# A change to a kernel

A Trainium2 kernel in raw Bass for eight cores. Each change is traced through the code before it is run; then its result is given, and at the end why.

## The inputs

From the reference program:

~~~python
kernel_name = 'mk_dlrm_tower_d1_rec_r8_9814b5'
~~~

The reference program's inputs, by name, type and shape, before any split over the cores:

~~~text
dense_ctx: float32 [2048, 16]
ids: int32 [2048, 40]
tbl_0: float32 [12500, 32]
tbl_1: float32 [1250, 32]
tbl_2: float32 [1000, 32]
tbl_3: float32 [12500, 32]
tbl_4: float32 [125000, 32]
tbl_5: float32 [125000, 32]
tbl_6: float32 [1000, 32]
tbl_7: float32 [125000, 32]
tbl_8: float32 [1250, 32]
tbl_9: float32 [1000, 32]
tbl_10: float32 [12500, 32]
tbl_11: float32 [1250, 32]
tbl_12: float32 [125000, 32]
tbl_13: float32 [12500, 32]
tbl_14: float32 [1250, 32]
tbl_15: float32 [1000, 32]
tbl_16: float32 [12500, 32]
tbl_17: float32 [12500, 32]
tbl_18: float32 [125000, 32]
tbl_19: float32 [12500, 32]
tbl_20: float32 [125000, 32]
tbl_21: float32 [1000, 32]
tbl_22: float32 [1000, 32]
tbl_23: float32 [1000, 32]
tbl_24: float32 [12500, 32]
tbl_25: float32 [12500, 32]
tbl_26: float32 [12500, 32]
tbl_27: float32 [1250, 32]
tbl_28: float32 [1000, 32]
tbl_29: float32 [1000, 32]
tbl_30: float32 [1000, 32]
tbl_31: float32 [12500, 32]
tbl_32: float32 [1000, 32]
tbl_33: float32 [1250, 32]
tbl_34: float32 [12500, 32]
tbl_35: float32 [1000, 32]
tbl_36: float32 [1000, 32]
tbl_37: float32 [1250, 32]
tbl_38: float32 [1000, 32]
tbl_39: float32 [12500, 32]
W_top1: float32 [796, 512]
b_top1: float32 [512]
W_top2: float32 [512, 256]
b_top2: float32 [256]
W_top3: float32 [256, 1]
L0_rec_W: float32 [780, 32, 32]
~~~

## The kernel

This version passes the check below. Lines that stand in the diff are not repeated here, as marked.

~~~python
import math
from contextlib import ExitStack
import numpy as np
import concourse.bass as bass
from concourse import mybir
from concourse.alu_op_type import AluOpType as ALU
F32 = mybir.dt.float32
I32 = mybir.dt.int32
ACT = mybir.ActivationFunctionType
CORES = 8
P = 128
FIELDS = 40
DIM = 32
PER = P // DIM
GROUPS = FIELDS // PER
BATCH = 2048
ROWS = BATCH // CORES
BT = ROWS // P
# ... lines 19 to 25 stand in the diff
SMALL = (2, 6, 9, 15, 21, 22, 23, 28, 29, 30, 32, 35, 36, 38, 1, 8, 11, 14, 27, 33)[:PER * HOT_GROUPS]
SMALL_ROWS = (1000,) * 14 + (1250,) * 6
HOT = len(SMALL)
GROUP_ROWS = [max(SMALL_ROWS[PER * g:PER * (g + 1)]) for g in range(HOT_GROUPS)]
CHUNKS = [-(-rows // P) for rows in GROUP_ROWS]
CHUNK_AT = [sum(CHUNKS[:g]) for g in range(HOT_GROUPS + 1)]
CHUNK_OF = [(g, c) for g in range(HOT_GROUPS) for c in range(CHUNKS[g])]
CHUNK_COLS = PER * DIM
TABLE_AT = [CHUNK_COLS * at for at in CHUNK_AT]
COLD = tuple(f for f in range(FIELDS) if f not in SMALL)
ORDER = [0] * FIELDS
for _i, _n in enumerate(HOT_AT):
    ORDER[PER * _n:PER * (_n + 1)] = SMALL[PER * _i:PER * (_i + 1)]
for _i, _n in enumerate(COLD_AT):
    ORDER[PER * _n:PER * (_n + 1)] = COLD[PER * _i:PER * (_i + 1)]
DIAGONAL = (((0, (1, 2)), (1, (3,))), ((2, (1, 3)), (3, (0,))))
TILES = 4
def all_units():
    halves = [(n, h) for n in range(GROUPS) for h in range(n)]
    at = [[] for _ in range(GROUPS)]
    waiting, diagonals = [], []
    for n in range(GROUPS):
        waiting += [(m, h) for m, h in halves if m == n]
        while len(waiting) > 1:
            two = sorted((waiting.pop(0), waiting.pop(0)), key=lambda x: x[1])
            at[n] += [("quad", two, 0), ("quad", two, 1)]
        if n % 2:
            diagonals.append(("diagonal", n - 1))
        if len(diagonals) == 2:
            at[n] += diagonals
            diagonals = []
    at[GROUPS - 1] += diagonals + [("half", half) for half in waiting]
    return at
# ... lines 59 to 74 stand in the diff
    if _u[0] == "quad":
        FIRST_COL.append(_cols if _u[2] == 0 else FIRST_COL[-1])
        _cols += 2 * P if _u[2] == 1 else 0
    else:
# ... lines 79 to 85 stand in the diff
    unit, out = UNIT_LIST[u], []
    for j in range(TILES):
        i, k = divmod(j, 2)
        if unit[0] == "quad":
            n, h = unit[1][k]
            q = 2 * unit[2] + i
            out.append((FIRST_COL[u] + P * k, [(q, PER * n + q, h, range(PER))]))
        elif unit[0] == "half":
            n, h = unit[1]
            out.append((FIRST_COL[u] + P * j, [(j, PER * n + j, h, range(PER))]))
        else:
            n = unit[1] + k
            out.append((FIRST_COL[u] + P * j, [(q, PER * n + q, n, places) for q, places in DIAGONAL[i]]))
    return out
def last_group(u):
    unit = UNIT_LIST[u]
# ... lines 102 to 131 stand in the diff
        self.slots = []
        self.free = [0.0] * T_RING
        self.pe, self.dve, self.act = START, 0.0, 0.0
# ... lines 135 to 170 stand in the diff
        self.product_at.append(self.dve)
        return self.dve
    def copied(self, length):
        self.act = max(self.act, self.pe + MATMUL_TO_OTHER) + length
        return self.act
    def could_start(self):
        out = []
# ... lines 178 to 217 stand in the diff
        return first
    def take(self, start, step):
# ... lines 220 to 296 stand in the diff
            return ctx.enter_context(nc.sbuf_tensor(name, shape, dt))
        def ps(name, shape):
# ... lines 299 to 305 stand in the diff
        table = sb("table", [P, TABLE_AT[-1]])
        gathered = sb("gathered", [P, len(COLD_AT), BT, P])
        emb = sb("emb", [P, GROUPS, ROWS])
        w_sb = sb("w_sb", [P, W_COLS])
        prod = sb("prod", [P, PROD_RING, TILES, ROWS])
# ... lines 311 to 317 stand in the diff
        h2 = sb("h2", [P, M2, ROWS])
        y = sb("y_sb", [1, ROWS])
        blank = sb("blank", [P, ROWS])
        blank2 = sb("blank2", [P, 1])
# ... lines 322 to 334 stand in the diff
        table_loaded = [sem(f"table_loaded{g}") for g in range(HOT_GROUPS)]
        dense_loaded = sem("dense_loaded")
        w_loaded = [sem(f"w_loaded{p}") for p in range(PIECES)]
        w1_loaded = sem("w1_loaded")
        w2_loaded = sem("w2_loaded")
# ... lines 340 to 346 stand in the diff
        drained = sem("drained")
# ... lines 348 to 357 stand in the diff
        a2_ready = sem("a2_ready")
        y_ready = sem("y_ready")
        y_copied = sem("y_copied")
        y_stored = sem("y_stored")
# ... lines 362 to 385 stand in the diff
            for i, n in enumerate(COLD_AT):
                for q in range(PER):
                    k = PER * n + q
                    for t in range(BT):
                        pace = GATHER_PACE[BT * (PER * i + q) + t]
                        if pace and pace != GATHER_PACE[BT * (PER * i + q) + t - 1]:
                            pool.wait_ge(p_ready, pace)
                        nc.gpsimd.indirect_dma_start(
                            gathered[:, i, t, DIM * q:DIM * (q + 1)], None, tables[ORDER[k]],
                            bass.IndirectOffsetOnAxis(ap=idx[:, t, k:k + 1], axis=0),
                        ).then_inc(gather_done[i], 16)
                        before = BT * (PER * i + q) + t
                        if before:
                            pool.wait_ge(paused, before)
                        nc.gpsimd.memset(pause[:, :], 0.0).then_inc(paused, 1)
        @block.tensor
# ... lines 402 to 417 stand in the diff
                slot_free(s)
# ... lines 419 to 436 stand in the diff
                q, f = fields[0][:2]
                rows = slice(DIM * q, DIM * (q + 1))
                if UNIT_LIST[u][0] != "quad":
                    rows = slice(P // 2 * (q // 2), P // 2 * (q // 2 + 1))
                return nc.tensor.matmul(t_ps[:, s % T_RING, j, :], w_sb[rows, col:col + P], emb[rows, f // PER, :],
                                        start=True, stop=True)
            def unit_ready(u):
                if u in FIRST_OF_PIECE:
                    pe.wait_ge(w_loaded[PIECE_OF[u]], 16)
                if u in FIRST_OF_GROUP:
                    pe.wait_ge(emb_ready, last_group(u) + 1)
            def fill_two(s, u):
                unit_ready(u)
                unit_ready(u + 1)
                if s[0] >= T_RING and not {SLOTS[i - T_RING][0] for i in s} <= {"unit"}:
                    slot_free(s[0])
                slot_free(s[1])
                if UNIT_LIST[u][0] == "quad":
                    tile(s[0], u, 0)
                    tile(s[0], u, 2)
                    tile(s[1], u + 1, 0)
                    tile(s[1], u + 1, 2)
                    tile(s[0], u, 1)
                    tile(s[0], u, 3).then_inc(t_ready, 1)
                    tile(s[1], u + 1, 1)
                    tile(s[1], u + 1, 3).then_inc(t_ready, 1)
                else:
                    for i in range(2):
                        tile(s[i], u + i, 0)
                        tile(s[i], u + i, 2)
# ... lines 467 to 522 stand in the diff
                        if k == M1 - 1:
                            last.then_inc(h2_ready, 1)
                for k in range(M2):
                    pe.wait_ge(a2_ready, k + 1)
# ... lines 527 to 532 stand in the diff
                elif step == "look_up":
# ... lines 534 to 569 stand in the diff
                    done = nc.scalar.activation(h2[:, m, :], t_ps[:, s2 % T_RING, 2 * m, :], ACT.Relu,
                                                bias=b2_sb[:, m:m + 1])
                    done._wait_ge(h2_ready, m + 1)
                    done.then_inc(a2_ready, 1)
                done = nc.scalar.copy(y[0:1, :], t_ps[0:1, s3 % T_RING, 0, :])
                done._wait_ge(y_ready, 1)
                done.then_inc(y_copied, 1)
                act.wait_ge(y_copied, 1)
# ... lines 578 to 591 stand in the diff
        @block.vector
        def _(dve):
# ... lines 594 to 606 stand in the diff
                                 (prod[:, u % PROD_RING, :, :], t_ps[:, s % T_RING, :, :]))
                if unit[0] == "quad":
                    h, g = (x[1] for x in unit[1])
                    second = emb[:, h:g + 1:max(g - h, 1), :].unsqueeze(1)
                elif unit[0] == "half":
                    second = emb[:, unit[1][1]:unit[1][1] + 1, :].unsqueeze(1)
                else:
                    second = emb[:, unit[1]:unit[1] + 2, :].unsqueeze(1)
# ... lines 615 to 639 stand in the diff
def pair_number(i, j):
    return i * FIELDS - i * (i + 1) // 2 + (j - i - 1)
def pair_of(first, second):
    return pair_number(min(first, second), max(first, second)), first > second
def build(shapes):
    nc = bass.Bass("TRN2", target_bir_lowering=False)
    aps = {k: nc.dram_tensor(k, shape, mybir.dt.from_np(dtype), kind="ExternalInput").ap()
           for k, (shape, dtype) in shapes.items()}
    out = nc.dram_tensor("y", (1, ROWS), F32, kind="ExternalOutput").ap()
    tower(nc, aps["ids"], aps["hot_ids"], aps["consts"], aps["hot_tables"], aps["dense_w"],
          {f: aps[f"tbl_{f}"] for f in COLD}, aps["weights"], aps["w1"], aps["w2"], out)
    return nc
def kernel(**inputs):
    from concourse.bass_utils import run_bass_kernel_spmd
    a = {k: np.asarray(v) for k, v in inputs.items()}
    pairs = a["L0_rec_W"]
    turned = pairs.transpose(0, 2, 1)
    weights = np.zeros((PER, DIM, W_COLS // DIM, DIM), np.float32)
    w1 = np.zeros((P, ZBLOCKS, H1), np.float32)
    for u in range(UNITS):
        for j, (col, fields) in enumerate(tile_pairs(u)):
            block, row = z_place(u, j)
            for q, field, h, places in fields:
                for p in places:
                    k, is_turned = pair_of(ORDER[field], ORDER[PER * h + p])
                    weights[q, :, col // DIM + p, :] = turned[k] if is_turned else pairs[k]
                    w1[row + p, block] = a["W_top1"][k]
    consts = np.zeros((P, CONSTS), np.float32)
    consts[np.arange(P), IDENT + np.arange(P)] = 1.0
# ... lines 669 to 675 stand in the diff
    hot_tables = np.zeros((P, TABLE_AT[-1]), np.float32)
    for i, f in enumerate(SMALL):
        g, q = divmod(i, PER)
        rows = np.zeros((CHUNKS[g] * P, DIM), np.float32)
        rows[:SMALL_ROWS[i]] = a[f"tbl_{f}"]
        for c in range(CHUNKS[g]):
            col = TABLE_AT[g] + CHUNK_COLS * c + DIM * q
            hot_tables[:, col:col + DIM] = rows[P * c:P * (c + 1)]
    shared = {
        "weights": weights.reshape(P, W_COLS),
        "w1": w1,
        "consts": consts,
        "hot_tables": hot_tables,
        "w2": np.ascontiguousarray(a["W_top2"].reshape(M1, P, H2).transpose(1, 0, 2)),
# ... lines 690 to 696 stand in the diff
    dense_w = [np.concatenate([dense_t[c], a["W_top1"][-DENSE:]], axis=1) for c in range(CORES)]
    maps = [{**shared, "ids": np.ascontiguousarray(ids[c]), "hot_ids": np.ascontiguousarray(hot_ids[c]),
             "dense_w": np.ascontiguousarray(dense_w[c])}
            for c in range(CORES)]
    nc = build({k: (v.shape, v.dtype) for k, v in maps[0].items()})
    r = run_bass_kernel_spmd(nc, maps, core_ids=list(range(CORES)))
    return np.concatenate([r.results[c]["y"].reshape(ROWS, 1) for c in range(CORES)])
~~~

## The check

Each version is built for the chip and then run in the instruction-level simulator with its race detector on. The run must end, and the outputs must be finite and agree with the reference within bounds. A version can fail by a data race, a semaphore race, a deadlock, NaN or inf, wrong values, a read of memory that it has not written, or a refusal by the build. The simulator fills memory that was never written with NaN and refuses most reads of bytes that still belong to an earlier tile.

## Change 1, to the kernel above

~~~diff
--- before.py
+++ after.py
@@ -19,7 +19,7 @@
 DENSE = 16
 H1, H2 = 512, 256
 M1, M2 = H1 // P, H2 // P
-KIND = "HHHGHGGHGG"
+KIND = "HHHGHGGGGG"
 HOT_AT = [n for n in range(GROUPS) if KIND[n] == "H"]
 COLD_AT = [n for n in range(GROUPS) if KIND[n] == "G"]
 HOT_GROUPS = len(HOT_AT)
@@ -59,16 +59,12 @@
 UNITS_AT = all_units()
 UNIT_LIST = [u for us in UNITS_AT for u in us]
 UNITS = len(UNIT_LIST)
-TWO_BLOCKS = 2 * P // (TILES * PER)
-LAST = UNITS // TWO_BLOCKS * TWO_BLOCKS
-ZBLOCKS = 2 * (UNITS // TWO_BLOCKS) + 1
-SELS = P // (4 * PER)
-assert UNITS - LAST == 2
+SELS = P // (TILES * PER)
+BLOCK_STARTS = [*range(0, UNITS, SELS)]
+BLOCK_ENDS = [*BLOCK_STARTS[1:], UNITS]
+ZBLOCKS = len(BLOCK_STARTS)
 def z_place(u, j):
-    if u >= LAST:
-        return ZBLOCKS - 1, DIM * j + PER * (u - LAST)
-    r = u % TWO_BLOCKS
-    return 2 * (u // TWO_BLOCKS) + j % 2, DIM * (2 * (r % 2) + j // 2) + PER * (r // 2)
+    return u // SELS, DIM * j + PER * (u % SELS)
 FIRST_COL = []
 _cols = 0
 for _u in UNIT_LIST:
@@ -79,7 +75,8 @@
         FIRST_COL.append(_cols)
         _cols += TILES * P
 W_COLS = _cols
-PIECES = 3
+PIECE_GROUPS = (3, 6, 7, 9)
+PIECES = len(PIECE_GROUPS)
 def end_col(u):
     return FIRST_COL[u] + (2 if UNIT_LIST[u][0] == "quad" else TILES) * P
 def tile_pairs(u):
@@ -102,30 +99,46 @@
     if unit[0] == "quad":
         return max(n for n, _ in unit[1])
     return unit[1][0] if unit[0] == "half" else unit[1] + 1
-PIECE_ENDS = []
-for _p in range(PIECES):
-    _want = W_COLS * (_p + 1) // PIECES
-    PIECE_ENDS.append(min((end_col(u) for u in range(UNITS) if end_col(u) >= _want), default=W_COLS))
-PIECE_ENDS[-1] = W_COLS
+PIECE_ENDS = [max(end_col(u) for u in range(UNITS) if last_group(u) <= n) for n in PIECE_GROUPS]
 PIECE_OF = [min(p for p in range(PIECES) if PIECE_ENDS[p] >= end_col(u)) for u in range(UNITS)]
 T_RING = 3
 PROD_RING = 6
 HOT_RING = 8
-WARM = 7
+WARM = 8
 PAUSE = 240
-EARLY, LATE = (0, 1), (2, 3)
-MIDDLE = 4
-HOT_IDS_AT = (12, 18, 26, 33, 80)
-TABLES_AT = (17, 23, 31, 39, 86)
-WEIGHTS_AT = (52, 70, 98)
-LAYER1_AT = 105
-GATHER_AT, GATHER_EVERY = 24, 4.3
-GATHER_BEHIND = 18
+QUARTERS = (0, 2, 1, 3)
+Z_BANK, TURN_BANK = 0, 1
+IDS_BYTES, TABLE_BYTES, CONST_BYTES = 4 * P * PER * ROWS, 4 * P * P, 4 * P * 400
+FIRST_LOAD, BYTES_EACH = 9.3, 115e3
+GATHER_BEHIND = 17
+GATHER_FIRST, GATHER_EACH, GATHER_LANDS = 15, 3.45, 10
 START = 15
 FILL, FILL_HALVES, DRAIN, TURN, MATMUL, CHANGE = 2.5, 4.6, 2.35, 1.5, 1.0, 0.45
 MATMUL_TO_OTHER, TO_MATMUL = 0.3, 0.45
 LAYER1_ROOM = 1.0
-ONE_HOT, PRODUCT, COPY, COPY2 = 1.7, 2.75, 1.1, 1.6
+FILL_DELAY = 0.6
+LENGTHS = {"look_up": 0.0, "turn": TURN, "drain_units": DRAIN}
+ONE_HOT, ONE_HOT_ACT, PRODUCT, COPY = 1.95, 4.8, 2.75, 1.1
+def load_order():
+    loads = [("first", 0, 4 * P * FIRST)]
+    for g in range(HOT_GROUPS):
+        if g == 3:
+            loads.append(("weights", 0, 4 * P * PIECE_ENDS[0]))
+        loads.append(("hot_ids", g, IDS_BYTES))
+        loads.append(("table", g, TABLE_BYTES * CHUNKS[g]))
+        if g == 0:
+            loads.append(("consts", 0, CONST_BYTES))
+    loads += [("weights", 1, 4 * P * (PIECE_ENDS[1] - PIECE_ENDS[0])), ("dense", 0, 4 * DENSE * (ROWS + H1)),
+              ("weights", 2, 4 * P * (PIECE_ENDS[2] - PIECE_ENDS[1])), ("w1", 0, 4 * P * ZBLOCKS * H1),
+              ("weights", 3, 4 * P * (PIECE_ENDS[3] - PIECE_ENDS[2])), ("w2", 0, 4 * P * M1 * H2)]
+    return loads
+FIRST = BT * FIELDS + max(CHUNKS) + 1
+LOADS = load_order()
+LANDS = {}
+_bytes = 0
+for _what, _i, _n in LOADS:
+    _bytes += _n
+    LANDS[_what, _i] = FIRST_LOAD + _bytes / BYTES_EACH
 class Plan:
     def __init__(self):
         self.order = [("warm",)]
@@ -135,36 +148,48 @@
         self.emb = []
         self.one_hots = []
         self.looked_up = []
+        self.gathers = []
         self.unit = 0
         self.undrained = []
         self.product_at = []
         self.z_at = {}
         self.z_free = 0.0
-        self.middle_out = None
-        layer1 = [("middle", k, m) for k in ("dense", *range(MIDDLE)) for m in LATE]
-        layer1 += [("early", k, m) for k in ("dense", *range(ZBLOCKS - 1)) for m in EARLY]
-        layer1 += [("late", k, m) for k in ("middle", *range(MIDDLE, ZBLOCKS - 1)) for m in LATE]
-        layer1 += [(kind, ZBLOCKS - 1, m) for kind, ms in (("early", EARLY), ("late", LATE)) for m in ms]
-        self.layer1 = layer1
+        self.turn_free = 0.0
+        self.layer1 = {m: ["dense", *range(ZBLOCKS)] for m in QUARTERS}
     def slot(self, *what):
         self.slots.append(what)
         return len(self.slots) - 1
     def slot_at(self, ahead=0):
         return max(self.free[(len(self.slots) + i) % T_RING] for i in range(ahead + 1))
+    def next_one_hot(self):
+        ready = LANDS["hot_ids", CHUNK_OF[len(self.one_hots)][0]]
+        k = len(self.one_hots) - HOT_RING
+        if k >= 0:
+            if k >= len(self.looked_up):
+                return None
+            ready = max(ready, self.looked_up[k])
+        return min((max(self.dve, ready) + ONE_HOT, "dve"), (max(self.act, ready) + ONE_HOT_ACT, "act"))
     def one_hots_before(self, time, want=math.inf):
         while len(self.one_hots) < min(CHUNK_AT[-1], want):
-            k = len(self.one_hots)
-            g, c = CHUNK_OF[k]
-            start = max(self.dve, HOT_IDS_AT[g])
-            if k >= HOT_RING:
-                if k - HOT_RING >= len(self.looked_up):
-                    return
-                start = max(start, self.looked_up[k - HOT_RING])
-            if start + ONE_HOT > time:
+            made = self.next_one_hot()
+            if made is None or made[0] > time:
                 return
-            self.dve = start + ONE_HOT
-            self.one_hots.append(self.dve)
-            self.order.append(("one_hot", g, c))
+            if made[1] == "dve":
+                self.dve = made[0]
+            else:
+                self.act = made[0]
+            self.order.append(("one_hot", made[1], *CHUNK_OF[len(self.one_hots)]))
+            self.one_hots.append(made)
+    def gathered_at(self, i):
+        for j in range(len(self.gathers), BT * PER * (i + 1)):
+            time = self.gathers[-1] + GATHER_EACH if j else GATHER_FIRST
+            pace = gather_pace(j)
+            if pace > len(self.product_at):
+                return math.inf
+            if pace:
+                time = max(time, self.product_at[pace - 1] + MATMUL_TO_OTHER)
+            self.gathers.append(time)
+        return self.gathers[BT * PER * (i + 1) - 1] + GATHER_LANDS
     def product(self, s):
         self.dve = max(self.dve, self.pe + MATMUL_TO_OTHER) + PRODUCT
         self.free[s % T_RING] = self.dve
@@ -178,40 +203,47 @@
         n = len(self.emb)
         if n < GROUPS and KIND[n] == "H":
             g = HOT_AT.index(n)
-            made = len(self.one_hots)
-            rest = max(self.dve, HOT_IDS_AT[g]) + ONE_HOT * (CHUNK_AT[g + 1] - made)
-            ready = [self.one_hots[k] if k < made else rest for k in range(CHUNK_AT[g], CHUNK_AT[g + 1])]
-            out.append((max(self.slot_at(), TABLES_AT[g], ready[-1] - len(ready) + 1), 1, ("look_up", n, g)))
+            ends = [x[0] for x in self.one_hots[CHUNK_AT[g]:CHUNK_AT[g + 1]]]
+            rest = CHUNK_AT[g + 1] - max(CHUNK_AT[g], len(self.one_hots))
+            if rest:
+                each = ONE_HOT * ONE_HOT_ACT / (ONE_HOT + ONE_HOT_ACT)
+                ends.append(max(min(self.dve, self.act), LANDS["hot_ids", g]) + ONE_HOT + each * (rest - 1))
+            ready = max(ends) - MATMUL * CHUNKS[g] + 1
+            out.append((max(self.slot_at(), LANDS["table", g], ready), 1, ("look_up", n, g)))
         elif n < GROUPS:
-            i = COLD_AT.index(n)
-            out.append((max(self.slot_at(), GATHER_AT + GATHER_EVERY * BT * PER * (i + 1)), 1, ("turn", n)))
+            out.append((max(self.turn_free, self.gathered_at(COLD_AT.index(n))), 1, ("turn", n)))
         u = self.unit
-        if u < UNITS and max(last_group(u), last_group(u + 1)) < n and len(self.undrained) < 2:
+        if u < UNITS and max(last_group(u), last_group(u + 1)) < n and len(self.undrained) < PROD_RING // 2:
             out.append((max(self.slot_at(1), self.emb[last_group(u)], self.emb[last_group(u + 1)],
-                            WEIGHTS_AT[PIECE_OF[u + 1]]), 0, ("fill_two", u)))
+                            LANDS["weights", PIECE_OF[u + 1]]), 0, ("fill_two", u)))
         if self.undrained:
             u, ready = self.undrained[0]
-            out.append((ready if u % TWO_BLOCKS else max(ready, self.z_free), 2, ("drain_units", u)))
-        ready = self.layer1_ready(u)
-        if ready is not None:
-            out.append((ready, 3, ("layer1",)))
+            out.append((max(ready, self.z_free), 2, ("drain_units", u)))
+        out.append((self.next_layer1()[0], 3, ("layer1",)))
         return [(max(self.pe, ready + TO_MATMUL), rank, step) for ready, rank, step in out if ready < math.inf]
-    def layer1_ready(self, u):
-        if not self.layer1:
-            return None
-        kind, k, m = self.layer1[0]
-        if kind == "early" and k == "dense":
-            return max(LAYER1_AT, self.middle_out)
+    def next_layer1(self):
+        return min(((self.piece_ready(ks[0], m), i, m) for i, (m, ks) in enumerate(self.layer1.items()) if ks),
+                   default=(math.inf, 0, 0))
+    def piece_ready(self, k, m):
         if k == "dense":
-            return LAYER1_AT
-        if k == "middle":
-            return self.slot_at() if u == UNITS else None
-        return self.z_at.get(k)
+            ready = max(LANDS["w1", 0], LANDS["dense", 0])
+        else:
+            ready = max(self.z_at.get(k, math.inf), LANDS["w1", 0])
+        if m == 3:
+            if self.unit < UNITS:
+                return math.inf
+            return ready if ("late",) in self.slots else max(ready, self.slot_at())
+        if m == 2 and len(self.emb) < GROUPS:
+            return math.inf
+        return max(ready, self.z_free if m == 1 else self.turn_free)
     def choose(self):
         steps = self.could_start()
         if not steps:
             return None
         first = min(steps, key=lambda x: (round(2 * x[0]), x[1]))
+        fill = next((x for x in steps if x[1] == 0), None)
+        if fill and first[1] in (1, 2) and first[0] + LENGTHS[first[2][0]] > fill[0] + FILL_DELAY:
+            return fill
         others = [x for x in steps if x[1] < 3]
         if first[1] == 3 and others and first[0] + LAYER1_ROOM > min(x[0] for x in others):
             first = min(others, key=lambda x: (round(2 * x[0]), x[1]))
@@ -220,77 +252,78 @@
         kind, *a = step
         if kind == "look_up":
             n, g = a
-            s = self.slot("turn", n)
+            s = self.slot("look_up", n)
             self.pe = start + CHANGE
             for k in range(CHUNK_AT[g], CHUNK_AT[g + 1]):
                 self.one_hots_before(math.inf, k + 1)
-                self.pe = max(self.pe, self.one_hots[k] + TO_MATMUL) + MATMUL
+                self.pe = max(self.pe, self.one_hots[k][0] + TO_MATMUL) + MATMUL
                 self.looked_up.append(self.pe + MATMUL_TO_OTHER)
-            self.order += [("look_up", s, g), ("out", s, n)]
+            self.order += [("look_up", s, g), ("looked_up_out", s, n)]
             self.free[s % T_RING] = self.copied(COPY)
             self.emb.append(self.act)
         elif kind == "turn":
-            s = self.slot("turn", a[0])
+            self.one_hots_before(start + TURN)
             self.pe = start + TURN
-            self.free[s % T_RING] = self.copied(COPY)
-            self.emb.append(self.act)
-            self.order += [("turn", s, a[0]), ("out", s, a[0])]
+            self.emb.append(self.copied(COPY))
+            self.turn_free = self.copied(COPY)
+            self.order += [("turn", a[0]), ("turned_out", a[0])]
         elif kind == "fill_two":
             u = a[0]
-            length = FILL if UNIT_LIST[u][0] == "quad" else FILL_HALVES
+            length, second = (FILL, 0.0) if UNIT_LIST[u][0] == "quad" else (FILL_HALVES / 2, FILL_HALVES / 2)
             self.one_hots_before(start + length)
             self.pe = start + length
             s = [self.slot("unit", u), self.slot("unit", u + 1)]
             self.order.append(("fill_two", s, u))
             self.product(s[0])
+            self.pe += second
             self.undrained.append((u, self.product(s[1])))
             self.unit += 2
         elif kind == "drain_units":
             u = self.undrained.pop(0)[0]
             self.pe = start + DRAIN
             self.order.append(("drain_units", u))
-            if (u + 2) % TWO_BLOCKS == 0 or u + 2 == UNITS:
-                blocks = sorted({z_place(u, j)[0] for j in range(TILES)})
-                self.order.append(("zout", blocks))
-                self.z_free = self.copied(COPY2)
-                self.z_at.update({k: self.z_free for k in blocks})
+            if u + 2 in BLOCK_ENDS:
+                self.order.append(("zout", u // SELS))
+                self.z_at[u // SELS] = self.copied(COPY)
+                self.z_free = self.copied(COPY)
         else:
             self.pe = start + CHANGE
             others = [x[0] for x in self.could_start() if x[1] < 3]
-            while (ready := self.layer1_ready(self.unit)) is not None and ready <= self.pe:
+            while self.next_layer1()[0] <= self.pe:
                 if others and self.pe + MATMUL / 2 > min(others):
                     break
-                kind, k, m = self.layer1.pop(0)
+                m = self.next_layer1()[2]
+                if m == 3 and ("late",) not in self.slots:
+                    self.slot("late")
                 self.pe += MATMUL
-                if (k, m) == ("middle", LATE[0]):
-                    self.slot("late")
-                self.order.append(("layer1", kind, k, m))
-                if (kind, k, m) == ("middle", MIDDLE - 1, LATE[-1]):
-                    self.order.append(("middle_out",))
-                    self.middle_out = self.copied(COPY2)
+                self.order.append(("layer1", self.layer1[m].pop(0), m))
+def gather_pace(j):
+    first = next(u for u in range(UNITS) if last_group(u) >= COLD_AT[j // (BT * PER)])
+    return max(0, min(first, j - GATHER_BEHIND))
 def steps():
     plan = Plan()
     while (step := plan.choose()) is not None:
         plan.take(step[0], step[2])
-    assert plan.unit == UNITS and not plan.undrained and not plan.layer1
+    assert plan.unit == UNITS and not plan.undrained and not any(plan.layer1.values())
     plan.order.append(("layers23", plan.slot("layer2"), plan.slot("layer3")))
     return plan.order, plan.slots, [what for what in plan.slots if what[0] == "unit"], plan.product_at
 ORDERED, SLOTS, PRODUCTS, PRODUCT_AT = steps()
 assert PRODUCTS == [("unit", u) for u in range(UNITS)]
 SLOT_OF = [SLOTS.index(what) for what in PRODUCTS]
-ZOUTS = [x[1] for x in ORDERED if x[0] == "zout"]
-ZOUT_OF = {k: i for i, ks in enumerate(ZOUTS) for k in ks}
-assert [x[2] for x in ORDERED if x[0] == "out"] == list(range(GROUPS))
+assert [x[1] for x in ORDERED if x[0] == "zout"] == list(range(ZBLOCKS))
+assert [x[-1] for x in ORDERED if x[0] in ("looked_up_out", "turned_out")] == list(range(GROUPS))
 FIRST_OF_GROUP = [u for u in range(UNITS) if last_group(u) > max([last_group(v) for v in range(u)], default=-1)]
 LATE_SLOT = SLOTS.index(("late",))
-_layer1 = [x[1:] for x in ORDERED if x[0] == "layer1" and x[2] not in ("dense", "middle")]
-FIRST_OF_Z = [x for i, x in enumerate(_layer1) if ZOUT_OF[x[1]] not in [ZOUT_OF[y[1]] for y in _layer1[:i]]]
+_layer1 = [x[1:] for x in ORDERED if x[0] == "layer1"]
+FIRST_OF_Z = [next(x for x in _layer1 if x[0] == k) for k in range(ZBLOCKS)]
+FIRST_OF_QUARTER = [next(x for x in _layer1 if x[1] == m) for m in range(M1)]
+LAST_OF_QUARTER = [[x for x in _layer1 if x[1] == m][-1] for m in range(M1)]
+LAST_OF_TURN_BANK = [x for x in _layer1 if x[1] in (0, 2)][-1]
+ONE_HOTS = [x[1] for x in ORDERED if x[0] == "one_hot"]
+assert [x[2:] for x in ORDERED if x[0] == "one_hot"] == CHUNK_OF
+ONE_HOTS_MADE = [ONE_HOTS[:k + 1].count(ONE_HOTS[k]) for k in range(len(ONE_HOTS))]
 FIRST_OF_PIECE = [u for u in range(UNITS) if PIECE_OF[u] not in [PIECE_OF[v] for v in range(u)]]
-GATHER_PACE = []
-for _j in range(BT * PER * len(COLD_AT)):
-    _time = START + GATHER_EVERY * _j - GATHER_BEHIND
-    _first = next(u for u in range(UNITS) if last_group(u) >= COLD_AT[_j // (BT * PER)])
-    GATHER_PACE.append(min(_first, len([t for t in PRODUCT_AT if t <= _time])))
+GATHER_PACE = [gather_pace(j) for j in range(BT * PER * len(COLD_AT))]
 def tower(nc, ids, hot_ids, consts, hot_tables, dense_w, tables, weights, w1, w2, out):
     with ExitStack() as ctx:
         def sb(name, shape, dt=F32):
@@ -299,7 +332,8 @@
             return ctx.enter_context(nc.psum_tensor(name, shape, F32))
         def sem(name):
             return ctx.enter_context(nc.semaphore(name))
-        idx = sb("idx", [P, BT, FIELDS], I32)
+        first = sb("first", [P, FIRST], I32)
+        idx = first[:, 0:BT * FIELDS].rearrange("p (t f) -> p t f", t=BT)
         hot_idx = sb("hot_idx", [P, HOT_GROUPS, PER * ROWS], I32)
         one_hots = sb("one_hots", [P, HOT_RING, PER, ROWS])
         consts_sb = sb("consts_sb", [P, CONSTS])
@@ -311,7 +345,6 @@
         z = sb("z", [P, ZBLOCKS, ROWS])
         dense_sb = sb("dense_sb", [DENSE, ROWS + H1])
         dense, w1_dense = dense_sb[:, 0:ROWS], dense_sb[:, ROWS:]
-        middle_sb = sb("middle_sb", [P, len(LATE), ROWS])
         w1_sb = sb("w1_sb", [P, ZBLOCKS, H1])
         w2_sb = sb("w2_sb", [P, M1, H2])
         h1 = sb("h1", [P, M1, ROWS])
@@ -322,13 +355,16 @@
         pause = sb("pause", [P, PAUSE])
         ident = consts_sb[:, IDENT:IDENT + P]
         sel = consts_sb[:, SEL:SEL + SELS * DIM].rearrange("p (r m) -> p r m", r=SELS)
-        row_number = consts_sb[:, ROW:ROW + max(CHUNKS)]
+        row_number = first[:, BT * FIELDS:FIRST - 1].bitcast(F32)
+        one = first[:, FIRST - 1:FIRST].bitcast(F32)
         b1_sb = consts_sb[:, B1:B1 + M1]
         b2_sb = consts_sb[:, B2:B2 + M2]
         w3_sb = consts_sb[:, W3:W3 + M2]
         t_ps = ps("t_ps", [P, T_RING, TILES, ROWS])
-        h1_ps = ps("h1_ps", [P, M1 - len(LATE), ROWS])
-        z_ps = ps("z_ps", [P, 2, ROWS])
+        z_bank = ps("z_bank", [P, 2, ROWS])
+        turn_bank = ps("turn_bank", [P, 2, ROWS])
+        z_ps, turn_ps = z_bank[:, 0, :], turn_bank[:, 0, :]
+        h1_ps = [turn_bank[:, 1, :], z_bank[:, 1, :], turn_bank[:, 0, :], t_ps[:, LATE_SLOT % T_RING, 0, :]]
         idx_loaded = sem("idx_loaded")
         hot_loaded = [sem(f"hot_loaded{g}") for g in range(HOT_GROUPS)]
         consts_loaded = sem("consts_loaded")
@@ -340,7 +376,9 @@
         gather_done = [sem(f"gather_done{i}") for i in range(len(COLD_AT))]
         paused = sem("paused")
         blank_ready = sem("blank_ready")
-        hot_ready = sem("hot_ready")
+        dve_hot_ready = sem("dve_hot_ready")
+        act_hot_ready = sem("act_hot_ready")
+        act_distance = sem("act_distance")
         hot_used = sem("hot_used")
         t_ready = sem("t_ready")
         p_ready = sem("p_ready")
@@ -348,10 +386,10 @@
         turned = sem("turned")
         emb_ready = sem("emb_ready")
         z_out = sem("z_out")
-        middle_ready = sem("middle_ready")
-        middle_out = sem("middle_out")
+        z_free = sem("z_free")
+        turn_free = sem("turn_free")
         h1_ready = sem("h1_ready")
-        late_ready = sem("late_ready")
+        h1_dve_ready = sem("h1_dve_ready")
         b1_ready = sem("b1_ready")
         a1_ready = sem("a1_ready")
         h2_ready = sem("h2_ready")
@@ -362,24 +400,27 @@
         block = ctx.enter_context(nc.Block())
         @block.sync
         def _(sp):
-            def load_hot(g):
-                own = slice(TABLE_AT[g], TABLE_AT[g + 1])
-                sp.dma_start(hot_idx[:, g, :], hot_ids[g:g + 1, :].broadcast_to([P, PER * ROWS])).then_inc(hot_loaded[g], 16)
-                if g == 0:
+            def load(what, i):
+                own = slice(TABLE_AT[i], TABLE_AT[min(i + 1, HOT_GROUPS)]) if what == "table" else None
+                if what == "first":
+                    sp.dma_start(first[:, :], ids).then_inc(idx_loaded, 16)
+                elif what == "hot_ids":
+                    sp.dma_start(hot_idx[:, i, :], hot_ids[i:i + 1, :].broadcast_to([P, PER * ROWS])).then_inc(hot_loaded[i], 16)
+                elif what == "table":
+                    sp.dma_start(table[:, own], hot_tables[:, own]).then_inc(table_loaded[i], 16)
+                elif what == "consts":
                     sp.dma_start(consts_sb[:, :], consts).then_inc(consts_loaded, 16)
-                sp.dma_start(table[:, own], hot_tables[:, own]).then_inc(table_loaded[g], 16)
-            def load_weights(p):
-                first = PIECE_ENDS[p - 1] if p else 0
-                sp.dma_start(w_sb[:, first:PIECE_ENDS[p]], weights[:, first:PIECE_ENDS[p]]).then_inc(w_loaded[p], 16)
-            sp.dma_start(idx[:, :, :], ids).then_inc(idx_loaded, 16)
-            for g in range(HOT_GROUPS):
-                load_hot(g)
-            load_weights(0)
-            load_weights(1)
-            sp.dma_start(dense_sb[:, :], dense_w).then_inc(dense_loaded, 16)
-            sp.dma_start(w1_sb[:, :, :], w1).then_inc(w1_loaded, 16)
-            load_weights(2)
-            sp.dma_start(w2_sb[:, :, :], w2).then_inc(w2_loaded, 16)
+                elif what == "weights":
+                    first_col = PIECE_ENDS[i - 1] if i else 0
+                    sp.dma_start(w_sb[:, first_col:PIECE_ENDS[i]], weights[:, first_col:PIECE_ENDS[i]]).then_inc(w_loaded[i], 16)
+                elif what == "dense":
+                    sp.dma_start(dense_sb[:, :], dense_w).then_inc(dense_loaded, 16)
+                elif what == "w1":
+                    sp.dma_start(w1_sb[:, :, :], w1).then_inc(w1_loaded, 16)
+                else:
+                    sp.dma_start(w2_sb[:, :, :], w2).then_inc(w2_loaded, 16)
+            for what, i, _ in LOADS:
+                load(what, i)
         @block.gpsimd
         def _(pool):
             pool.wait_ge(idx_loaded, 16)
@@ -402,16 +443,15 @@
         def _(pe):
             def warm():
                 pe.wait_ge(blank_ready, 1)
-                for _ in range(WARM):
-                    nc.tensor.matmul(z_ps[:, 0, :], blank[:, 0:P], blank[:, :], start=True, stop=True)
+                for _ in range(WARM // 4):
+                    for half in (z_ps, h1_ps[1], turn_ps, h1_ps[0]):
+                        nc.tensor.matmul(half, blank[:, 0:P], blank[:, :], start=True, stop=True)
             def slot_free(s):
                 if s < T_RING:
                     return
                 what = SLOTS[s - T_RING]
-                if what[0] == "turn":
+                if what[0] == "look_up":
                     pe.wait_ge(emb_ready, what[1] + 1)
-                elif what[0] == "middle":
-                    pe.wait_ge(middle_out, 1)
                 else:
                     pe.wait_ge(p_ready, what[1] + 1)
             def look_up(s, g):
@@ -419,18 +459,22 @@
                 pe.wait_ge(table_loaded[g], 16)
                 for c in range(CHUNKS[g]):
                     k = CHUNK_AT[g] + c
-                    pe.wait_ge(hot_ready, k + 1)
+                    pe.wait_ge(dve_hot_ready if ONE_HOTS[k] == "dve" else act_hot_ready, ONE_HOTS_MADE[k])
                     for q in range(PER):
                         col = TABLE_AT[g] + CHUNK_COLS * c + DIM * q
                         last = nc.tensor.matmul(t_ps[DIM * q:DIM * (q + 1), s % T_RING, 0, :], table[:, col:col + DIM],
                                                 one_hots[:, k % HOT_RING, q, :], start=(c == 0), stop=(c == CHUNKS[g] - 1))
                     last.then_inc(hot_used, 1)
-            def turn(s, n):
+            def turn(n):
                 i = COLD_AT.index(n)
-                slot_free(s)
+                if i == 0:
+                    pe.wait_ge(consts_loaded, 16)
+                else:
+                    pe.wait_ge(turn_free, i)
                 pe.wait_ge(gather_done[i], 16 * PER * BT)
                 for t in range(BT):
-                    last = nc.tensor.transpose(t_ps[:, s % T_RING, 0, P * t:P * (t + 1)], gathered[:, i, t, :], ident)
+                    last = nc.tensor.matmul(turn_ps[:, P * t:P * (t + 1)], gathered[:, i, t, :], ident,
+                                            start=False, stop=True, skip_group_check=True)
                 last.then_inc(turned, 1)
             def tile(s, u, j):
                 col, fields = tile_pairs(u)[j]
@@ -467,56 +511,44 @@
                         tile(s[i], u + i, 1)
                         tile(s[i], u + i, 3).then_inc(t_ready, 1)
             def drain_units(u):
-                if u % TWO_BLOCKS == 0 and u:
-                    pe.wait_ge(z_out, u // TWO_BLOCKS)
+                if u in BLOCK_STARTS and u:
+                    pe.wait_ge(z_free, u // SELS)
                 pe.wait_ge(p_ready, u + 2)
-                if u < LAST:
-                    r = u % TWO_BLOCKS // 2
-                    for c in range(4):
-                        last = nc.tensor.matmul(z_ps[DIM * c:DIM * (c + 1), :, :], sel[:, r, :],
-                                                prod[:, (u + c // 2) % PROD_RING, 2 * (c % 2):2 * (c % 2) + 2, :],
-                                                start=(r == 0), stop=(r == SELS - 1))
-                else:
-                    for r in range(2):
-                        for j in range(TILES):
-                            last = nc.tensor.matmul(z_ps[DIM * j:DIM * (j + 1), 0, :], sel[:, r, :],
-                                                    prod[:, (u + r) % PROD_RING, j, :], start=(r == 0), stop=(r == 1))
+                for i in range(2):
+                    r = (u + i) % SELS
+                    for j in range(TILES):
+                        last = nc.tensor.matmul(z_ps[DIM * j:DIM * (j + 1), :], sel[:, r, :],
+                                                prod[:, (u + i) % PROD_RING, j, :], start=False,
+                                                stop=(u + i + 1 in BLOCK_ENDS), skip_group_check=True)
                 last.then_inc(drained, 1)
-            def layer1(kind, k, m):
-                i = m % len(LATE)
-                into = t_ps[:, LATE_SLOT % T_RING, i, :] if kind == "late" else h1_ps[:, i, :]
-                if (kind, k, i) == ("middle", "dense", 0):
+            def layer1(k, m, turns, blocks_out):
+                if m in (0, 2) and turns:
+                    pe.wait_ge(turn_free, turns)
+                if m == 1 and blocks_out:
+                    pe.wait_ge(z_free, blocks_out)
+                if m == 3 and (k, m) == FIRST_OF_QUARTER[m]:
+                    slot_free(LATE_SLOT)
+                if (k, m) == _layer1[0]:
                     pe.wait_ge(w1_loaded, 16)
                     pe.wait_ge(dense_loaded, 16)
-                if (kind, k, i) == ("early", "dense", 0):
-                    pe.wait_ge(middle_out, 1)
-                if (k, i) == ("middle", 0):
-                    slot_free(LATE_SLOT)
                 if k == "dense":
                     pair = w1_dense[:, P * m:P * (m + 1)], dense
-                elif k == "middle":
-                    pair = ident, middle_sb[:, i, :]
                 else:
                     pair = w1_sb[:, k, P * m:P * (m + 1)], z[:, k, :]
-                    if (kind, k, m) in FIRST_OF_Z:
-                        pe.wait_ge(z_out, ZOUT_OF[k] + 1)
-                done = nc.tensor.matmul(into, *pair, start=(k in ("dense", "middle") and i == 0),
-                                        stop=(k == (MIDDLE if kind == "middle" else ZBLOCKS) - 1), skip_group_check=True)
-                if (kind, k, m) == ("middle", MIDDLE - 1, LATE[-1]):
-                    done.then_inc(middle_ready, 1)
-                elif (kind, k, m) == ("early", ZBLOCKS - 1, EARLY[-1]):
+                    if (k, m) in FIRST_OF_Z:
+                        pe.wait_ge(z_out, k + 1)
+                done = nc.tensor.matmul(h1_ps[m], *pair, start=(m == 3 and (k, m) == FIRST_OF_QUARTER[m]),
+                                        stop=((k, m) == LAST_OF_QUARTER[m]), skip_group_check=True)
+                if (k, m) == LAST_OF_TURN_BANK:
                     done.then_inc(h1_ready, 1)
-                elif (kind, k, m) == ("late", ZBLOCKS - 1, LATE[-1]):
-                    done.then_inc(late_ready, 1)
+                elif m in (1, 3) and (k, m) == LAST_OF_QUARTER[m]:
+                    done.then_inc(h1_dve_ready, 1)
             def layers23(s2, s3):
                 pe.wait_ge(w2_loaded, 16)
                 slot_free(s2)
                 slot_free(s3)
                 for k in range(M1):
-                    if k in LATE:
-                        pe.wait_ge(b1_ready, LATE.index(k) + 1)
-                    else:
-                        pe.wait_ge(a1_ready, k + 1)
+                    pe.wait_ge((a1_ready, b1_ready)[k % 2], k // 2 + 1)
                     for m in range(M2):
                         last = nc.tensor.matmul(t_ps[:, s2 % T_RING, 2 * m, :], w2_sb[:, k, P * m:P * (m + 1)], h1[:, k, :],
                                                 start=(k == 0), stop=(k == M1 - 1))
@@ -527,6 +559,7 @@
                     last = nc.tensor.matmul(t_ps[0:1, s3 % T_RING, 0, :], w3_sb[:, k:k + 1], h2[:, k, :],
                                             start=(k == 0), stop=(k == M2 - 1))
                 last.then_inc(y_ready, 1)
+            blocks_out = turns = 0
             for step, *a in ORDERED:
                 if step == "warm":
                     warm()
@@ -534,36 +567,50 @@
                     look_up(*a)
                 elif step == "turn":
                     turn(*a)
+                    turns += 1
                 elif step == "fill_two":
                     fill_two(*a)
                 elif step == "drain_units":
                     drain_units(*a)
+                elif step == "zout":
+                    blocks_out += 1
                 elif step == "layer1":
-                    layer1(*a)
+                    layer1(*a, turns, blocks_out)
                 elif step == "layers23":
                     layers23(*a)
         @block.scalar
         def _(act):
-            def emb_out(s, n):
+            def looked_up_out(s, n):
                 done = nc.scalar.copy(emb[:, n, :], t_ps[:, s % T_RING, 0, :])
-                if KIND[n] == "H":
-                    done._wait_ge(hot_used, CHUNK_AT[HOT_AT.index(n) + 1])
-                else:
-                    done._wait_ge(turned, COLD_AT.index(n) + 1)
+                done._wait_ge(hot_used, CHUNK_AT[HOT_AT.index(n) + 1])
                 done.then_inc(emb_ready, 1)
-            def zout(blocks):
-                u = TWO_BLOCKS * (blocks[0] // 2 + 1) - 2 if len(blocks) == 2 else LAST
-                n = len(blocks)
-                done = nc.scalar.copy(z[:, blocks[0]:blocks[0] + n, :], z_ps[:, 0:n, :])
-                done._wait_ge(drained, u // 2 + 1)
+            def turned_out(n):
+                done = nc.scalar.copy(emb[:, n, :], turn_ps)
+                done._wait_ge(turned, COLD_AT.index(n) + 1)
+                done.then_inc(emb_ready, 1)
+                act.wait_ge(emb_ready, n + 1)
+                nc.scalar.copy(turn_ps, blank[:, :]).then_inc(turn_free, 1)
+            def one_hot(g, c):
+                k = CHUNK_AT[g] + c
+                here = one_hots[:, k % HOT_RING, :, :].rearrange("p q b -> p (q b)")
+                if c == 0 or "act" not in ONE_HOTS[CHUNK_AT[g]:k]:
+                    act.wait_ge(hot_loaded[g], 16)
+                if k >= HOT_RING:
+                    act.wait_ge(hot_used, k - HOT_RING + 1)
+                nc.scalar.activation(here, hot_idx[:, g, :], ACT.Abs, bias=row_number[:, c:c + 1],
+                                     scale=-1.0).then_inc(act_distance, 1)
+                act.wait_ge(act_distance, ONE_HOTS_MADE[k])
+                nc.scalar.activation(here, here, ACT.Relu, bias=one, scale=-1.0).then_inc(act_hot_ready, 1)
+            def zout(k):
+                done = nc.scalar.copy(z[:, k, :], z_ps)
+                done._wait_ge(drained, BLOCK_ENDS[k] // 2)
                 done.then_inc(z_out, 1)
-            def middle():
-                done = nc.scalar.copy(middle_sb[:, :, :], h1_ps[:, :, :])
-                done._wait_ge(middle_ready, 1)
-                done.then_inc(middle_out, 1)
+                act.wait_ge(z_out, k + 1)
+                nc.scalar.copy(z_ps, blank[:, :]).then_inc(z_free, 1)
             def layers123(s2, s3):
-                for m in EARLY:
-                    done = nc.scalar.activation(h1[:, m, :], h1_ps[:, m, :], ACT.Relu, bias=b1_sb[:, m:m + 1])
+                act.wait_ge(consts_loaded, 16)
+                for m in (0, 2):
+                    done = nc.scalar.activation(h1[:, m, :], h1_ps[m], ACT.Relu, bias=b1_sb[:, m:m + 1])
                     done._wait_ge(h1_ready, 1)
                     done.then_inc(a1_ready, 1)
                 for m in range(M2):
@@ -578,14 +625,16 @@
                 act.dma_start(out, y[0:1, :]).then_inc(y_stored, 16)
             act.wait_ge(blank_ready, 1)
             nc.scalar.activation(blank2[:, :], blank[:, 0:1], ACT.Relu)
-            act.wait_ge(consts_loaded, 16)
+            act.wait_ge(idx_loaded, 16)
             for step, *a in ORDERED:
-                if step == "out":
-                    emb_out(*a)
+                if step == "one_hot" and a[0] == "act":
+                    one_hot(*a[1:])
+                elif step == "looked_up_out":
+                    looked_up_out(*a)
+                elif step == "turned_out":
+                    turned_out(*a)
                 elif step == "zout":
                     zout(*a)
-                elif step == "middle_out":
-                    middle()
                 elif step == "layers23":
                     layers123(*a)
             act.wait_ge(y_stored, 16)
@@ -594,13 +643,13 @@
             def one_hot(g, c):
                 k = CHUNK_AT[g] + c
                 if k == 0:
-                    dve.wait_ge(consts_loaded, 16)
-                if c == 0:
+                    dve.wait_ge(idx_loaded, 16)
+                if c == 0 or "dve" not in ONE_HOTS[CHUNK_AT[g]:k]:
                     dve.wait_ge(hot_loaded[g], 16)
                 if k >= HOT_RING:
                     dve.wait_ge(hot_used, k - HOT_RING + 1)
                 nc.vector.tensor_scalar(one_hots[:, k % HOT_RING, :, :].rearrange("p q b -> p (q b)"), hot_idx[:, g, :],
-                                        row_number[:, c:c + 1], None, ALU.is_equal).then_inc(hot_ready, 1)
+                                        row_number[:, c:c + 1], None, ALU.is_equal).then_inc(dve_hot_ready, 1)
             def product(u):
                 unit, s = UNIT_LIST[u], SLOT_OF[u]
                 result, first = (x.rearrange("p (i k) b -> p i k b", i=2) for x in
@@ -615,25 +664,24 @@
                 done = nc.vector.tensor_tensor(result, first, second.broadcast_to([P, 2, 2, ROWS]), ALU.mult)
                 done._wait_ge(t_ready, u + 1)
                 done.then_inc(p_ready, 1)
-            def layer1_out(s):
-                for i, m in enumerate(LATE):
-                    done = nc.vector.tensor_scalar(h1[:, m, :], t_ps[:, s % T_RING, i, :], b1_sb[:, m:m + 1], 0.0,
-                                                   ALU.add, ALU.max)
-                    done._wait_ge(late_ready, 1)
+            def layer1_out():
+                dve.wait_ge(consts_loaded, 16)
+                for i, m in enumerate((1, 3)):
+                    done = nc.vector.tensor_scalar(h1[:, m, :], h1_ps[m], b1_sb[:, m:m + 1], 0.0, ALU.add, ALU.max)
+                    done._wait_ge(h1_dve_ready, i + 1)
                     done.then_inc(b1_ready, 1)
             nc.vector.memset(blank[:, :], 0.0).then_inc(blank_ready, 1)
             for step, *a in ORDERED:
-                if step == "one_hot":
-                    one_hot(*a)
+                if step == "one_hot" and a[0] == "dve":
+                    one_hot(*a[1:])
                 elif step == "fill_two":
                     product(a[1])
                     product(a[1] + 1)
                 elif step == "layers23":
-                    layer1_out(LATE_SLOT)
+                    layer1_out()
 IDENT = 0
 SEL = IDENT + P
-ROW = SEL + SELS * DIM
-B1 = ROW + max(CHUNKS)
+B1 = SEL + SELS * DIM
 B2 = B1 + M1
 W3 = B2 + M2
 CONSTS = W3 + M2 + 3
@@ -669,7 +717,6 @@
     for r in range(SELS):
         for p in range(PER):
             consts[DIM * p:DIM * (p + 1), SEL + DIM * r + PER * r + p] = 1.0
-    consts[:, ROW:ROW + max(CHUNKS)] = np.arange(P)[:, None] + P * np.arange(max(CHUNKS))
     consts[:, B1:B1 + M1] = a["b_top1"].reshape(M1, P).T
     consts[:, B2:B2 + M2] = a["b_top2"].reshape(M2, P).T
     consts[:, W3:W3 + M2] = a["W_top3"].reshape(M2, P).T
@@ -690,7 +737,10 @@
     }
     for f in COLD:
         shared[f"tbl_{f}"] = np.ascontiguousarray(a[f"tbl_{f}"])
-    ids = a["ids"][:, list(ORDER)].reshape(CORES, BT, P, FIELDS).transpose(0, 2, 1, 3)
+    ids = a["ids"][:, list(ORDER)].reshape(CORES, BT, P, FIELDS).transpose(0, 2, 1, 3).reshape(CORES, P, -1)
+    row_number = np.ones((P, max(CHUNKS) + 1), np.float32)
+    row_number[:, :-1] = np.arange(P)[:, None] + P * np.arange(max(CHUNKS))
+    ids = np.concatenate([ids, np.broadcast_to(row_number.view(np.int32), (CORES, *row_number.shape))], axis=2)
     hot_ids = a["ids"][:, list(SMALL)].reshape(CORES, ROWS, HOT_GROUPS, PER).transpose(0, 2, 3, 1)
     hot_ids = hot_ids.reshape(CORES, HOT_GROUPS, PER * ROWS)
     dense_t = a["dense_ctx"].reshape(CORES, ROWS, DENSE).transpose(0, 2, 1)
~~~

### Trace

1. The diff in order.
 - KIND: 4 hot groups, 6 gathered.
 - `z_place`, BLOCK_STARTS/ENDS: one z block per 8 units.
 - PIECE_GROUPS: four weight pieces.
 - Constants and `load_order`: load order and modelled landing times.
 - Plan: one-hots on DVE or ACT, `turn` without a ring slot, layer 1 as four quarters ordered by `next_layer1`, up to 3 undrained pairs.
 - `gather_pace`: new pacing.
 - Buffers: `first` holds ids, row numbers and a one; `z_bank` and `turn_bank` each hold two halves; `h1_ps` is a list of four halves.
 - Semaphores: `dve_hot_ready`, `act_hot_ready`, `act_distance`, `z_free`, `turn_free`, `h1_dve_ready`.
 - PE: `warm`, `turn`, `drain_units`, `layer1`, `layers23`. ACT: `turned_out`, `one_hot`, `zout`. DVE: `layer1_out`.
 - Host: row numbers move from consts to ids.

2. Counts. There are 45 halves, so 22 quad pairs give 44 units, plus 5 diagonals and 1 half: UNITS=50. SELS=128//16=8. BLOCK_STARTS is 0,8,...,48, BLOCK_ENDS is 8,...,48,50, and ZBLOCKS=7. Drain u=0 writes rows 32j+4r+p with r=0,1; `z_place` gives 32j+4(u%8). Drain u=48 uses r=0,1 in block 6. The two agree.

3. PSUM space. `t_ps` takes 3*4*256*4 = 12288 bytes, or 6 banks, and the two new tensors take one each: 8 in all. In SBUF the larger pieces are w_sb 34816, one_hots 32768, prod 24576, table 17408, hot_idx 16384 and w1 14336; the whole is near 182 KiB, well below 208 KiB.

4. Do matmuls with `start=False` add to something known? `warm` runs `for half in (z_ps, h1_ps[1], turn_ps, h1_ps[0])` twice with start=True and zero operands. The Trainium skill's PSUM page says a starting matmul clears the written bits of the whole bank and sets those of its own columns. Afterwards h1_ps[1] and h1_ps[0] have bits set over zero, while z_ps and turn_ps have bits clear. The first drain and turn overwrite, then bits are set. Later blocks add onto the zeros of `nc.scalar.copy(z_ps, blank[:, :])`, and ACT leaves the bits alone. Each drain output is exactly one 32-partition quadrant. h1_ps[2] reuses turn_ps only after all groups are turned and zeroed. The sums are right.

5. Bank sharing during the run. ACT reads z_ps after `drained` reaches BLOCK_ENDS[k]//2 and then zeroes it. The next drain waits `z_free, u // SELS`. A quarter-1 matmul waits `z_free, blocks_out`, the count of zouts already in PE's order. In turn_bank, turn i waits `turn_free, i`, and quarters 0 and 2 wait `turn_free, turns`. PE against ACT is closed in both banks.

6. Does PE read `sel` before consts land? Its only consts wait is in turn 0. Weights 0 land at 9.3+4314624/115e3 = 46.8, so fill 0 ends no earlier than 49.8 and its second product no earlier than 55.6. Turn 0 is ready at 15+7*3.45+10 = 49.15. No other fill is possible before group 3 exists, so turn 0 precedes the first drain. PE's wait comes first.

7. Prod ring of 6 with three undrained pairs. A fill needs fewer than 3 undrained, so before filling u at most pairs u-4 and u-2 remain. Pair u-6 was drained earlier in PE order. DVE waits `t_ready, u + 1`; matmuls complete in program order by the TensorE page of the Trainium skill, so the drain is finished.

8. One-hots. PE waits on the maker's own count. Chunk reuse waits `hot_used, k - HOT_RING + 1` on both engines. ACT's second activation waits act_distance, and Relu(1-|row-id|) is exact for integers. `first` is awaited through `idx_loaded` on both makers. Gather pacing stops at the first unit needing that group, so it waits only for products of earlier groups. These close.

9. Handover of layer 1. PE: `elif m in (1, 3) and (k, m) == LAST_OF_QUARTER[m]: done.then_inc(h1_dve_ready, 1)`. DVE: `for i, m in enumerate((1, 3))` with `_wait_ge(h1_dve_ready, i + 1)`. Value 1 releases the read of h1_ps[1] and value 2 that of h1_ps[3]. Does quarter 1 always end before quarter 3 in the planned order?

10. Run the plan at the end. The last piece of each quarter is k=6, since each list is popped from the front. After drain 48, `z_at[6] = self.copied(COPY)` gives T, and `self.z_free = self.copied(COPY)` gives T+1.1, because ACT is already at T. `piece_ready(6, 1)` is `max(ready, self.z_free)` = T+1.1. For m=3, unit equals UNITS, so it is T, or max(T, slot_at()) if the late slot is not yet taken. slot_at() is the end of an earlier unit's product, before the last drain and so below T. Quarters 0 and 2 are ready at T too.

11. `next_layer1` takes the minimum of `(ready, i, m)`, whatever PE's time is. Quarter 3's pieces dense and 0 to 5 have ready times at or below T, so they are popped before anything at T+1.1. At k=6 the keys are (T,0,0), (T,1,2), (T+1.1,2,1), (T,3,3). The pops are 0, 2, 3, then 1. The position of 1 before 3 in QUARTERS only breaks ties, and there is no tie. So (6,3) precedes (6,1) in ORDERED.

12. Consequence by semaphore value. (6,3) raises h1_dve_ready to 1. DVE's first instruction, with m=1, is released and reads h1_ps[1]. PE then issues (6,1), after `pe.wait_ge(z_free, 7)`, which writes h1_ps[1] without any wait on DVE. Nothing orders that write with the read. ACT's zeroing of z_ps, in the same bank and all partitions, is not ordered with the read either. DVE's other waits, such as consts_loaded and earlier t_ready, do not cover (6,1). Its second read, of h1_ps[3] at value 2, is sound.

13. Could the other quarters hide it? h1_ready is placed on LAST_OF_TURN_BANK by actual order, so ACT's reads are right. `b1_ready` only passes the premature h1[1] to layer 2. Neither adds an order for h1_ps[1].

14. Forecast: the zeroing and the accumulation idioms hold, and no deadlock shows. The inverted finish of quarters 1 and 3 follows from the plan's own arithmetic, so DVE reads h1_ps[1] unordered with PE's last accumulation and with ACT's write in that bank. Wrong values would follow, but the race detector should meet the unordered access first.

Verdict before the run: it fails with a data race (chance of passing: 6 in 100).

### Result

The version failed with a data race.

~~~text
PsumBankConflict: PSUM bank conflict (core 0): DVE READ(z_bank) and the earlier PE WRITE(z_bank) both use PSUM bank 6, partitions 0-31, and nothing orders them: the earlier instruction is PE instruction #588 and engine DVE is only synchronized with PE instructions through #581.
Prior Instruction I-1032 :  PE Matmult out=[dt.float32@z_bank_set+256:[[512, 128], [1, 256]]] in=[dt.float32@z_set+1536:[[1792, 128], [1, 256]], dt.float32@w1_sb_set+3200:[[3584, 128], [1, 128]]] start_tensor_calc=False stop_tensor_calc=True tile_size=(128, 128) tile_position=(0, 0)  update:S[h1_dve_ready]++1
Current Instruction I-1250 : DVE TensorScalarPtr wait:S[h1_dve_ready]>=1 out=[dt.float32@h1_set+256:[[1024, 128], [1, 256]]] in=[dt.float32@z_bank_set+256:[[512, 128], [1, 256]], dt.float32@consts_sb_set+385:[[395, 128], [1, 1]], 0] op0=AluOpType.add reverse0=False op1=AluOpType.max reverse1=False apply_transpose=False is_tensor_scalar_addr=False is_scalar_tensor_tensor=False is_tensor_tensor_scan=False negate_second_output=False  update:S[b1_ready]++1
~~~

## Trying a fix

Steps 10 to 12 found it: PE #588, which writes z_bank+256 (h1_ps[1]), is past #581, where DVE's synchronization ends at h1_dve_ready>=1. DVE must read quarters in PE's finishing order, and PE's b1_ready waits must follow it; swapping DVE alone would expose h1[1].

~~~diff
--- before.py
+++ after.py
@@ -320,4 +320,5 @@
 LAST_OF_QUARTER = [[x for x in _layer1 if x[1] == m][-1] for m in range(M1)]
 LAST_OF_TURN_BANK = [x for x in _layer1 if x[1] in (0, 2)][-1]
+DVE_QUARTERS = sorted((1, 3), key=lambda m: _layer1.index(LAST_OF_QUARTER[m]))
 ONE_HOTS = [x[1] for x in ORDERED if x[0] == "one_hot"]
 assert [x[2:] for x in ORDERED if x[0] == "one_hot"] == CHUNK_OF
@@ -549,5 +550,8 @@
                 slot_free(s3)
                 for k in range(M1):
-                    pe.wait_ge((a1_ready, b1_ready)[k % 2], k // 2 + 1)
+                    if k % 2:
+                        pe.wait_ge(b1_ready, DVE_QUARTERS.index(k) + 1)
+                    else:
+                        pe.wait_ge(a1_ready, k // 2 + 1)
                     for m in range(M2):
                         last = nc.tensor.matmul(t_ps[:, s2 % T_RING, 2 * m, :], w2_sb[:, k, P * m:P * (m + 1)], h1[:, k, :],
@@ -667,5 +671,5 @@
             def layer1_out():
                 dve.wait_ge(consts_loaded, 16)
-                for i, m in enumerate((1, 3)):
+                for i, m in enumerate(DVE_QUARTERS):
                     done = nc.vector.tensor_scalar(h1[:, m, :], h1_ps[m], b1_sb[:, m:m + 1], 0.0, ALU.add, ALU.max)
                     done._wait_ge(h1_dve_ready, i + 1)
~~~

DVE_QUARTERS becomes 3, 1. Value 1 then releases only h1_ps[3], and value 2 follows (6,1), which itself waits for ACT's last z_free. Layer 2 waits b1_ready 2 before k=1, so both halves of h1 are written. No buffer or semaphore is added, and DVE's waits depend only on earlier PE work, so no cycle arises. The remaining risk is a fault hidden behind this late message, such as wrong values in the layers after it. Chance of passing: 90 in 100.

The patched version passed the check.

The run confirms that the patch cures the fault (not run on a chip). Value 1 now releases only `h1_ps[3]`, value 2 `h1_ps[1]`. "DVE must read quarters in PE's finishing order" is false: reading quarter 1 first, awaiting 2, would also be ordered. Given up: layer 2's k=1 now waits for both DVE results, so it cannot overlap the second. No other printed place needs mending; `a1_ready` follows ACT's order.

## Why change 1 failed

The rule comes from the code: a count below the full one, on a semaphore that two compute instructions of one engine each raise by 1, as PE's last matmuls of quarters 1 and 3 do here, says how many have finished, and it says which only to a consumer that assumes the order in which they really finish.

Before the change, DVE awaited only `late_ready`, raised once by the last piece of a fixed `layer1` list, after both LATE halves.

A chip would be harmed too: DVE can read before the last accumulation, and the Trainium skill's PSUM page says a TensorE write and VectorE read together on one bank and quadrant raise an error and return wrong data.

The trace in hindsight. The forecast before the first run was right; steps 9 to 12 decided it.

Step 3 is false in "near 182 KiB": the tensors add up to about 182,100 bytes, which is about 178 KiB.

Recounted and correct: 50 units, 7 blocks, 4314624 bytes landing at 46.8, turn 0 at 49.15 and T against T+1.1. Step 12's second pair, ACT's zeroing of `z_ps` against DVE's read, is unordered in the failing code but is not in the message; in the patched version (6,1) follows the last `z_free` and DVE awaits (6,1), so that pair is ordered too. The patched version passed, so nothing else was hidden behind the error in this check. The stop at the error leaves the wrong values that step 14 expects untested.

To carry over. When two compute instructions of one engine, which complete in order as PE's matmuls do here, increment one semaphore and the consumer assigns a meaning to each count, take the meaning of each count from the order in which the increments are really emitted, as `DVE_QUARTERS` does, and not from a list that only breaks ties. Waiting for the full count before either use, or one semaphore per producer, is sound too.
